# A change to a kernel

A Trainium2 kernel in raw Bass for eight cores. Each change is traced through the code before it is run; then its result is given, and at the end why.

## The inputs

The reference program's inputs, by name, type and shape, before any split over the cores:

~~~text
x: float32 [8, 64, 256]
ctx_768: float32 [8, 1601, 192]
L0_xattn_Wq: float32 [256, 1024]
L0_xattn_Wk: float32 [192, 1024]
L0_xattn_Wv: float32 [192, 1024]
L0_xattn_Wo: float32 [1024, 256]
L0_xattn_bo: float32 [256]
L0_attn_norm_w: float32 [256]
L0_attn_x_proj_w: float32 [144, 256]
L0_attn_dt_proj_w: float32 [256, 16]
L0_attn_dt_proj_b: float32 [256]
L0_attn_A_log: float32 [256, 64]
L0_attn_D: float32 [256]
L0_attn_out_proj_w: float32 [256, 256]
L0_ffn_weight: float32 [256, 256]
L0_ffn_bias: float32 [256]
~~~

## The kernel

This version passes the check below. Parts that the changes do not touch are left out, as marked.

~~~python
from contextlib import ExitStack
import numpy as np
import concourse.bass as bass
import concourse.mybir as mybir
F32 = mybir.dt.float32
F32R = mybir.dt.float32r
I32 = mybir.dt.int32
ALU = mybir.AluOpType
ACT = mybir.ActivationFunctionType
AX = mybir.AxisListType
P = 128
NCORES = 8
NQ, DM = 64, 256
NK, DC = 1601, 192
HEADS, DH = 16, 64
INNER = HEADS * DH
PAIRS = INNER // P
DT = DC - P
STATE, RANK = 64, 16
LN_EPS, RMS_EPS = 1e-5, 1e-6
FP6_MAX, FP6_BLOCK, SCALE_FLOOR = 7.5, 32, 1e-30
ROUND = 1.5 * 2.0 ** 23
KT = -(-NK // P)
KLAST = NK - (KT - 1) * P
NKP = NK + NK % 2
NG = 4
GROUPS = [(-(-KT * g // NG), -(-KT * (g + 1) // NG) - -(-KT * g // NG)) for g in range(NG)]
CHUNKS = [(k * P, min(n * P, NK - k * P)) for k, n in GROUPS]
RH, RW = DC + 2, 2 * DC + 2
PARTS = [(0, 32), (32, 32)]
NP = len(PARTS)
LAST = NP - 1
TILES = HEADS * NQ // P
TILE_PART = [p for p, (_, n) in enumerate(PARTS) for _ in range(HEADS * n // P)]
FIRST_TILE = [HEADS * q0 // P for q0, _ in PARTS]
LAST_TILE = [HEADS * (q0 + n) // P - 1 for q0, n in PARTS]
HEADS_IN = [P // n for _, n in PARTS]
RUNS = []
# ... lines 39 to 43 left out
NS = [512 // n for _, n in PARTS]
SG = [STATE // s for s in NS]
NCH = [2 * s for s in SG]
CH0 = [sum(NCH[:p]) for p in range(NP)]
BC_LOADS = 2
NLAST = PARTS[LAST][1]
K3 = 3 * NLAST
QGROUPS = HEADS // 4
EARLY_Q = -(-HEADS_IN[0] // 4)
Q_BATCHES = [(0, EARLY_Q), (EARLY_Q, EARLY_Q + 1), (EARLY_Q + 1, QGROUPS)]
WARM_UP = 11
PT_BUFS = 4
def tile_groups_needed(t):
    p = TILE_PART[t]
    return -(-HEADS_IN[p] * (t - FIRST_TILE[p] + 1) // 4)
STAGES = {"project": [24], "rc_rep": [24], "b_low": [24], "rs": [25], "dt_bias": [26],
          "dt": [27], "dtx": [27], "dta": [28, 28, 28, 28, 29, 30, 30, 31], "b_diag": [28, 28, 28, 28],
          "dtx_cols": [28], "dtx_low": [28], "decay": [29, 29, 30, 30, 31], "u": [29], "scan": [30]}
POOL_BY_TURNS = [f"{name} {i}" for i in range(4) for name in ("dta", "b_diag")]
TIMETABLE = [(step, k, i, name) for k, (name, at) in enumerate(STAGES.items()) for i, step in enumerate(at)]
TIMETABLE = sorted((step, POOL_BY_TURNS.index(f"{name} {i}") if f"{name} {i}" in POOL_BY_TURNS else -1 if k < 7 else 99, k, i, name)
                   for step, k, i, name in TIMETABLE)
WDT_STEP, XB_STEP = 13, 9
LATE_QK = {4 + k: EARLY_Q + 1 + k for k in range(QGROUPS - EARLY_Q - 1)}
WO_STEPS, OP_STEP = (6, 9), 14
FWQ_STEPS = [step for step in range(7, 4 * TILES) if step % 4 != 2]
def at_step(step):
    return [(0, name, i) for when, _, _, i, name in TIMETABLE if when == step]
def misc_turns():
    turns = []
    for step in range(4 * TILES):
        t, c = step // 4, step % 4
        if t >= 2 and c == 2:
            turns.append(("o", t - 2))
        if t >= 2 and c == 3:
            turns += [("ao", t - 2), ("out", t - 2)]
        for name, when in (("wdt", WDT_STEP), ("xb", XB_STEP), ("project", STAGES["project"][0])):
            if step == when:
                turns.append((name, 0))
    return turns + [("o", TILES - 2), ("ao", TILES - 2), ("out", TILES - 2), ("out", TILES - 1)]
MISC_TURNS = misc_turns()
def dta_on_act(p, i):
    return p == LAST and i in (6, 7)
def dta_on_pool(p, i):
    return not dta_on_act(p, i)
def gate_on_dve(p, i):
    return p == LAST and i >= 4
def chunks_done(where, p, i, yes):
    n = sum(where(pp, ii) == yes for pp in range(p) for ii in range(NCH[pp]))
    return n + sum(where(p, ii) == yes for ii in range(i + 1))
def key_rows(kt):
    return P if kt < KT - 1 else KLAST
def build_program():
    nc = bass.Bass("TRN2", target_bir_lowering=False)
    def din(name, shape):
        return nc.dram_tensor(name, shape, F32, kind="ExternalInput").ap()
# ... lines 100 to 107 left out
    out_d = nc.dram_tensor("out", [NQ, DM], F32, kind="ExternalOutput").ap()
    bc_scratch = nc.dram_tensor("bc_scratch", [P * NQ], F32, kind="Internal").ap()
    es = ExitStack()
    def sb(name, shape, dt=F32):
        return es.enter_context(nc.sbuf_tensor(name, shape, dt))
    def sem(name):
        return es.enter_context(nc.semaphore(name))
# ... lines 115 to 123 left out
    norm_c, dtb_c, D_c = cols[:, 0:2], cols[:, 2:4], cols[:, 4:6]
# ... lines 125 to 142 left out
    NMAX = max(n for _, n in PARTS)
# ... lines 144 to 148 left out
    bc = [sb("bc" + i, [P, n]) for i, n in per_part]
    zdt0 = sb("zdt_part0", [P, 2, PARTS[0][1]])
    sp = [sb("sp" + i, [P, 2, n]) for i, n in per_part]
    dt_ = [sb("dt" + i, [P, 2, n]) for i, n in per_part]
# ... lines 153 to 157 left out
    decay_buf = [sb(f"decay{p}", [P, 2 * STATE * n]) for p, (_, n) in enumerate(PARTS)]
    state_buf = [sb(f"state{p}", [P, 2 * STATE * n]) for p, (_, n) in enumerate(PARTS)]
    bcr_buf = sb("bcr", [P, 2 * STATE * NMAX])
    def scan_view(bufs, p):
        return bufs[p][:].rearrange("p (h s q) -> p h s q", h=2, s=STATE)
    dA = [scan_view(decay_buf, p) for p in range(NP)]
    hs = [scan_view(state_buf, p) for p in range(NP)]
    after_pv = rows[0:K3, :, :].rearrange("p k d -> p (k d)")
    spare = state_buf[LAST]
    b_diag = [[v.rearrange("p (s q) -> p s q", q=NLAST) for v in both] for both in (
        [q[0:K3, k, 0:512] for q in (qpH, qpL) for k in range(2)],
        [after_pv[:, 512 * g:512 * (g + 1)] for g in range(SG[LAST])])]
    b_split = [qpL[0:K3, 0, 512:512 + STATE], after_pv[:, 2048:2048 + STATE]]
    dtx_cols = [qpH[0:K3, 0, 512:512 + 2 * P], after_pv[:, 2112:2112 + 2 * P]]
    rc3, dtx = ([v.rearrange("p (h r q) -> p h r q", h=2, r=3) for v in both] for both in (
        (spare[:, 512:512 + 2 * K3], oraw[:, 2 * STATE:2 * STATE + 2 * K3]),
        (spare[:, 1024:1024 + 2 * K3], prob[:, 1024:1024 + 2 * K3])))
    seed = oraw[:, 0:2 * STATE].rearrange("p (h s) -> p h s", h=2)
    bcr = [(ct[:].bitcast(F32) if p == LAST else bcr_buf)[:, 0:2 * STATE * n].rearrange("p (w s q) -> p w s q", w=2, s=STATE)
           for p, (_, n) in enumerate(PARTS)]
    HW = DM // 2
    fq = [prob[:, HW * i:HW * (i + 1)] for i in range(5)]
    fscale, finv = (sb(n, [P, HW // FP6_BLOCK]) for n in ("fscale", "finv"))
    fsq = prob[:, HW * 5:HW * 6]
    fsum, fve, flog, fguess, fnew = (sb(n, [P, 1]) for n in ("fsum", "fve", "flog", "fguess", "fnew"))
    fqT = sb("fqT", [P, 2, NQ])
    out_sb, out_mean = xb, sb("out_mean", [NQ, 1])
    st, mv, ve0 = sb("st", [NQ, 6]), sb("mv", [NQ, 2]), sb("ve0", [NQ, 1])
    x0log, x0guess, x0rs = (sb(n, [NQ, 1]) for n in ("x0log", "x0guess", "x0rs"))
    xst, xmv = sb("xst", [NQ, 6]), sb("xmv", [NQ, 2])
    wq = decay_buf[0][:, 0:2048].rearrange("p (j k c) -> p j k c", j=QGROUPS, k=2)
    wk = decay_buf[1][:, 0:2048].rearrange("p (j m c) -> p j m c", j=QGROUPS, m=2)
    ctA, ctB = state_buf[0][:, 0:NK], state_buf[1][:, 0:NK]
    raw = bcr_buf[:, 0:KT * DC].rearrange("p (k d) -> p k d", k=KT)
    qd = bcr_buf[:, KT * DC:KT * DC + INNER].rearrange("p (m c) -> p m c", m=PAIRS)
    xp_dt, dtwT = (bcr_buf[0:RANK, KT * DC + INNER + DM * k:KT * DC + INNER + DM * k + DM] for k in range(2))
    fw_tmp = [decay_buf[1][:, 2048 + 2 * DM * i:2048 + 2 * DM * (i + 1)] for i in range(4)]
    bank = [es.enter_context(nc.psum_tensor(f"bank{i}", [P, 512], F32)) for i in range(8)]
    o_bank, misc = bank[6], bank[7]
    Q_BANK, QP_BANK = [bank[4], bank[5], bank[4]], [bank[6 + j % 2] for j in range(QGROUPS)]
    bc_ps = [(bank[0] if p == LAST else misc)[:, 0:n] for p, (_, n) in enumerate(PARTS)]
    z_ps = [(bank[2] if p == LAST else misc)[:, n:3 * n].rearrange("p (h q) -> p h q", h=2) for p, (_, n) in enumerate(PARTS)]
    ms_ps = [misc[:, 3 * n:4 * n] for _, n in PARTS]
    bT_ps = [bank[5][0:K3, 0:STATE] if p == LAST else misc[0:K3, P:P + STATE] for p in range(NP)]
    dtxT_ps = [(bank[0] if p == LAST else misc)[0:K3, 2 * P:4 * P] for p in range(NP)]
    def ps_pair(b, k):
        return b[:, P + 2 * NLAST * k:P + 2 * NLAST * (k + 1)].rearrange("p (h q) -> p h q", h=2)
    rguess1 = ps_pair(misc, 0)
    xw1, xD1 = (ps_pair(bank[0], k) for k in range(2))
    red_ps = [[bank[2 * h][:, 0:256] if p == LAST else bank[1][:, 256 * h:256 * h + 256] for h in range(2)] for p in range(NP)]
    fw_ps, c_ps, out_ps, var_ps, fT_ps = bank[3], bank[4], bank[5], bank[6], bank[1]
    mean_ps = bank[0][0:NQ, 3 * P:3 * P + 1]
    u_ps = [[misc if i == 0 else bank[3] if i % 2 else bank[6] for i in range(NCH[0])],
            [(misc, bank[6], bank[3])[i % 3] for i in range(NCH[LAST])]]
    s_x, s_xb, s_vec = sem("x_loaded"), sem("residual_loaded"), sem("vectors_loaded")
    s_wq = [sem(f"wq_loaded{j}") for j in range(QGROUPS)]
    s_wk = [sem(f"wk_loaded{j}") for j in range(QGROUPS)]
    s_ct = [sem(f"ctx_columns_loaded{c}") for c in range(NG)]
    s_raw = [sem(f"ctx_rows_loaded{g}") for g in range(NG)]
    s_wv, s_wo, s_small, s_fw = (sem(n) for n in ("wv_loaded", "wo_loaded", "small_weights_loaded", "ffn_weight_loaded"))
    s_id0, s_ident, s_const, s_cleared = sem("ident_cleared"), sem("ident_ready"), sem("constants_ready"), sem("constants_cleared")
    s_ve, s_guess, s_x0 = sem("x_variance"), sem("x_rsqrt_guess"), sem("x_normalized")
    s_x0T, s_xT0 = sem("x_transposed"), sem("x_columns_ready")
    s_q, s_qdA, s_qdD = sem("q_summed"), sem("q_low_placed"), sem("q_high_placed")
    s_qp, s_qpH, s_qpL = sem("qprime_summed"), sem("qprime_high"), sem("qprime_low")
    s_ctH, s_ctL, s_ctTh, s_ctT = sem("ctx_high"), sem("ctx_low"), sem("ctx_tail_high"), sem("ctx_tail")
    s_rowH, s_rowL = sem("rows_high"), sem("rows_low")
    s_wdt_mm = sem("dt_weight_summed")
    s_expA, s_negA = sem("exp_a_log"), sem("neg_a")
# ... lines 227 to 233 left out
    s_misc, s_last_oT, s_last_ao = sem("misc_bank_read"), sem("last_oT_copied"), sem("last_ao_copied")
    s_op, s_sq, s_bcp, s_ms, s_zp, s_var, s_var1, s_rsq = (sem(n) for n in (
        "out_projected", "squared", "bc_projected", "mean_square", "dt_projected", "variances", "rms_variance", "rsqrt_guess"))
    s_bc, s_bcst, s_sp = (sem(n) for n in (
        "bc_ready", "bc_stored", "softplus_log"))
    s_z, s_xD, s_dt, s_dtx = ([sem(f"{n}_part{p}") for p in range(NP)] for n in ("dt_folded", "skip_ready", "dt_ready", "dt_x_ready"))
    s_cr = [[sem(f"c_loaded{p}_{k}") for k in range(BC_LOADS)] for p in range(NP)]
    s_decay0 = sem("first_decays_cleared")
    s_dtaP, s_dA, s_dAx = sem("dta_ready_pool"), sem("decay_ready"), sem("state_decay_ready")
    s_rc3 = sem("residual_repeated")
    s_bT, s_bH, s_bL = sem("b_transposed"), sem("b_high"), sem("b_low")
    s_bd, s_xwA = sem("b_spread"), sem("scaled_residual_ready")
    s_dxT, s_dxH, s_dxL = sem("dtx_transposed"), sem("dtx_high"), sem("dtx_low")
    s_seed0, s_seed1, s_seed, s_u = sem("seed_exponent"), sem("seed_decay"), sem("seed_ready"), sem("u_summed")
    s_scan = [sem(f"scan_done_part{p}") for p in range(NP)]
# ... lines 249 to 255 left out
    def wait(eng, s, value):
        if value > 0:
            eng.wait_ge(s, value)
    def linker(eng, s):
        count = [0]
        def mark(ins):
            count[0] += 1
            ins.then_inc(s, 1)
        def sync():
            eng.wait_ge(s, count[0])
        def link(ins):
            mark(ins)
            sync()
        return mark, sync, link
    def chunk(p, i):
        h, g = i // SG[p], i % SG[p]
        return h, g, slice(g * NS[p], (g + 1) * NS[p])
    def tokens(p):
        return slice(PARTS[p][0], PARTS[p][0] + PARTS[p][1])
    def dta_done(p, i):
        return s_dtaP, chunks_done(dta_on_pool, p, i, True)
    def gate_done(p, i):
        on = gate_on_dve(p, i)
        return (s_gD if on else s_gP), chunks_done(gate_on_dve, p, i, on)
    def pt_of(t, g):
        return bank[4 + g % 2] if t < TILES - 1 or g < 2 else bank[g - 2]
    def oT_of(t):
        return misc if t < TILES - 1 else bank[4]
    def o_of(t):
        return o_bank if t < TILES - 1 else bank[2]
    def ao_of(t):
        return misc if t < TILES - 1 else bank[5]
    act_states = [NS[LAST] * i + k for i in range(NCH[LAST]) if dta_on_act(LAST, i) for k in range(NS[LAST])]
    ACT_STATES = [act_states[3 * i:3 * i + 3] if i < 5 else act_states[15:] for i in range(6)]
    def decay_done(p, i):
        if dta_on_act(p, i):
            return s_dAx, act_states.index(NS[p] * i + NS[p] - 1) + 1
        return s_dA, sum(not dta_on_act(pp, ii) for pp in range(p + 1) for ii in range(NCH[pp] if pp < p else i + 1))
    def misc_turn(name, k):
        return MISC_TURNS.index((name, k))
    def qprime_columns(q, j, run):
        p0, count, n = run
        c0 = HEADS * PARTS[p0][0]
        return q[:, :, c0:c0 + HEADS * n * count].rearrange("p k (r c) -> p k r c", r=count)[:, :, :, 4 * n * j:4 * n * (j + 1)]
    def qprime_bank(j, run):
        p0, count, n = run
        c0 = 4 * PARTS[p0][0]
        return QP_BANK[j][:].rearrange("p (k c) -> p k c", k=2)[:, :, c0:c0 + 4 * n * count].rearrange(
            "p k (r c) -> p k r c", r=count)
    def dta(eng, p, i):
        h, g, s = chunk(p, i)
        n = PARTS[p][1] - 1
        return eng.tensor_tensor(dA[p][:, h, s, 1:], dt_[p][:, h, 1:].unsqueeze(1).broadcast_to([P, NS[p], n]),
                                 negA[:, h, s].unsqueeze(2).broadcast_to([P, NS[p], n]), ALU.mult)
    def b_spread(eng, p, g):
        s = slice(g * NS[p], (g + 1) * NS[p])
        return eng.tensor_tensor(b_diag[p][g], b_split[p][:, s].bitcast(F32).unsqueeze(2).broadcast_to([K3, NS[p], NLAST]),
                                 same_token[:].unsqueeze(1).broadcast_to([K3, NS[p], NLAST]), ALU.mult)
    def by_block(v):
        return v.rearrange("p (k e) -> p k e", e=FP6_BLOCK)
    def spread(v, p):
        return v.unsqueeze(1).broadcast_to([P, 2, PARTS[p][1]])
    QUANT_OPS = 13
# ... lines 319 to 351 left out
    with es, nc.Block() as block:
        @block.sync
        def _(sp_):
            sp_.dma_start(x0[:], x_d).then_inc(s_x, 16)
            def load_q(j):
                sp_.dma_start(wq[:, j], wq_d[j]).then_inc(s_wq[j], 16)
                sp_.dma_start(wk[:, j], wk_d[j]).then_inc(s_wk[j], 16)
            def load_columns(c):
                c0, n = CHUNKS[c]
                sp_.dma_start(ctA[:, c0:c0 + n], ctxT_d[0:P, c0:c0 + n]).then_inc(s_ct[c], 16)
                sp_.dma_start(ctB[:, c0:c0 + n], ctxT_d[P:P + 2 * DT, c0:c0 + n]).then_inc(s_ct[c], 16)
            def load_rows(g):
                k0, n = GROUPS[g]
                full = n if k0 + n < KT else n - 1
                src = ctx_d[k0 * P:(k0 + full) * P, :].rearrange("(k p) d -> p k d", k=full)
                sp_.dma_start(raw[:, k0:k0 + full, :], src).then_inc(s_raw[g], 16)
                if full < n:
                    sp_.dma_start(raw[0:KLAST, KT - 1, :], ctx_d[(KT - 1) * P:NK, :]).then_inc(s_raw[g], 16)
# ... lines 370 to 387 left out
            for p, (q0, n) in enumerate(PARTS):
                sp_.wait_ge(s_bc, p + 1)
                mine = bc_scratch[P * q0:P * (q0 + n)]
                sp_.dma_start(mine.rearrange("(s q) -> s q", q=n)[STATE:P], bc[p][STATE:P, :]).then_inc(s_bcst, 16)
                sp_.wait_ge(s_rowL, NG)
                sp_.wait_ge(s_qp, QGROUPS)
# ... lines 394 to 405 left out
        def _(pool):
# ... lines 407 to 440 left out
            link(pool.tensor_tensor(same_token[:], ident[0:K3, 0:NLAST], ident[0:K3, NLAST:2 * NLAST], ALU.add))
            pool.tensor_tensor(same_token[:], same_token[:], ident[0:K3, 2 * NLAST:K3], ALU.add).then_inc(s_const, 1)
            half = PAIRS // len(WO_STEPS)
            for k in range(len(WO_STEPS)):
# ... lines 445 to 448 left out
            pool.wait_ge(s_wmean, len(WO_STEPS) + 2)
            pool.tensor_tensor(opc[:], opT[:], op_mean[:].unsqueeze(2).broadcast_to([P, 2, DM]), ALU.subtract).then_inc(s_opc, 1)
            def tail(p, name, i):
                n = PARTS[p][1]
                rs0, rs1 = rs[p][:, 0, :], rs[p][:, 1, :]
                if name == "project":
                    pool.wait_ge(s_qpL, QGROUPS * len(RUNS))
                    pool.wait_ge(s_ctL, NG)
                    pool.memset(dA[0][:, :, :, 0], 0.0).then_inc(s_decay0, 1)
                    pool.wait_ge(s_sq, 1)
                    pool.tensor_tensor(xw0[:], rc[:, :, tokens(p)], norm_c[:].unsqueeze(2).broadcast_to([P, 2, n]), ALU.mult)
                    mark(pool.tensor_tensor(xD[p][:], rc[:, :, tokens(p)], D_c[:].unsqueeze(2).broadcast_to([P, 2, n]), ALU.mult))
                if name == "rs":
                    tmp, out, guess, v = rnew[:, :, 0:n], rs[p][:], rguess[:, :, 0:n], ve[:, :, 0:n]
                    pool.wait_ge(s_rsq, 1)
                    link(pool.tensor_tensor(tmp, guess, guess, ALU.mult))
                    link(pool.tensor_tensor(tmp, tmp, v, ALU.mult))
                    link(pool.tensor_scalar(tmp, tmp, -0.5, 1.5, ALU.mult, ALU.add))
                    link(pool.tensor_tensor(out, tmp, guess, ALU.mult))
                if name == "dt_bias":
                    pool.wait_ge(s_misc, misc_turn("project", p) + 1)
                    link(pool.tensor_tensor(zdt0[:], zdt0[:], spread(rs1, p), ALU.mult))
                    pool.tensor_tensor(zdt0[:], zdt0[:], dtb_c[:].unsqueeze(2).broadcast_to([P, 2, n]), ALU.add).then_inc(s_z[p], 1)
                    mark(pool.tensor_tensor(wsq0[:], rs1, rs1, ALU.mult))
                    link(pool.tensor_tensor(rms0[:], ve[:, 1, 0:n], rs1, ALU.mult))
                    mark(pool.tensor_tensor(xw0[:], xw0[:], spread(wsq0[:], p), ALU.mult))
                    link(pool.tensor_tensor(rms0[:], rms0[:], rs0, ALU.mult))
                    pool.tensor_tensor(xD[p][:], xD[p][:], spread(rms0[:], p), ALU.mult).then_inc(s_xD[p], 1)
                if name == "dt":
                    pool.wait_ge(s_sp, 1)
                    pool.tensor_tensor(dt_[p][:], dt_[p][:], sp[p][:], ALU.add).then_inc(s_dt[p], 1)
                if name == "dtx":
                    pool.wait_ge(s_dt[p], 1)
                    sync()
                    pool.tensor_tensor(dtx[p], xw0[:].unsqueeze(2).broadcast_to([P, 2, 3, n]),
                                       dt_[p][:].unsqueeze(2).broadcast_to([P, 2, 3, n]), ALU.mult).then_inc(s_dtx[p], 1)
                if name in ("dta", "gate"):
                    h, g, s = chunk(p, i)
                if name == "b_diag":
                    pool.wait_ge(s_const, 2)
                    pool.wait_ge(s_bL, p + 1)
                    b_spread(pool, p, i).then_inc(s_bd, 1)
                if name == "seed_decay":
                    pool.wait_ge(s_o, TILES)
                    pool.wait_ge(s_dt[p], 1)
                    pool.wait_ge(s_negA, 1)
                    pool.tensor_tensor(seed, dt_[p][:, :, 0:1].broadcast_to([P, 2, STATE]), negA[:], ALU.mult).then_inc(s_seed0, 1)
                if name == "seed":
                    pool.wait_ge(s_seed1, 1)
                    pool.wait_ge(s_scan[p - 1], SG[p - 1] * (i + 1))
                    pool.tensor_tensor(seed[:, i], seed[:, i], hs[p - 1][:, i, :, PARTS[p - 1][1] - 1], ALU.mult).then_inc(s_seed, 1)
                if name == "dta" and dta_on_pool(p, i):
                    pool.wait_ge(s_dt[p], 1)
                    pool.wait_ge(s_negA, 1)
                    dta(pool, p, i).then_inc(s_dtaP, 1)
                if name == "gate":
                    pool.wait_ge(s_scan[p], i + 1)
                    pool.wait_ge(s_cr[p][g * BC_LOADS // SG[p]], 16)
                    pool.tensor_tensor(dA[p][:, h, s], hs[p][:, h, s], bcr[p][:, 1, s, :], ALU.mult).then_inc(s_gP, 1)
# ... lines 508 to 531 left out
        def _(act):
# ... lines 533 to 537 left out
            act.wait_ge(s_x0T, 1)
            act.activation(xT0[:].rearrange("p h q -> p (h q)"), bank[5][:, 0:2 * NQ], ACT.Copy).then_inc(s_xT0, 1)
            def place_q(batch):
                b, (j0, j1) = Q_BANK[batch], Q_BATCHES[batch]
                act.wait_ge(s_q, j1)
                act.wait_ge(s_cleared, 1)
                act.activation(qd[0:DH, 2 * j0:2 * j1, 0:NQ],
                               b[0:DH, 0:P * (j1 - j0)].rearrange("p (m q) -> p m q", q=NQ),
                               ACT.Copy, scale=DH ** -0.5).then_inc(s_qdA, j1 - j0)
            def qprime_high(j):
                act.wait_ge(s_qp, j + 1)
                for run in RUNS:
                    act.activation(qprime_columns(qpH, j, run), qprime_bank(j, run), ACT.Copy).then_inc(s_qpH, 1)
            def columns_tail(c):
                c0, n = CHUNKS[c]
                act.wait_ge(s_ct[c], 32)
                act.activation(ctT[:, c0:c0 + n], ctB[:, c0:c0 + n], ACT.Copy).then_inc(s_ctTh, 1)
            def rows_high(g):
                k0, n = GROUPS[g]
                full = n if k0 + n < KT else n - 1
                act.wait_ge(s_raw[g], 16 * (1 + (full < n)))
                last = act.activation(rows[:, k0:k0 + full, 0:DC], raw[:, k0:k0 + full, :], ACT.Copy)
                if full < n:
                    last = act.activation(rows[0:KLAST, KT - 1, 0:DC], raw[0:KLAST, KT - 1, :], ACT.Copy)
                last.then_inc(s_rowH, 1)
            def exp_of_chunk(t, c):
                c0, n = CHUNKS[c]
                act.wait_ge(s_nmax, t + 1)
                wait(act, s_pt, NG * (t - 1) + c + 1)
                act.activation(prob[:, c0:c0 + n], bank[c][:, 0:n], ACT.Exp,
                               bias=nmax[:, t % 2:t % 2 + 1]).then_inc(s_exp, 1)
            def high_of_group(t, g):
                k0, n = GROUPS[g]
                i = NG * t + g
                act.wait_ge(s_pt, i + 1)
                wait(act, s_pv, i + 1 - PT_BUFS)
                act.activation(ptH[i % PT_BUFS][:, 0:n, :], pt_of(t, g)[:, 0:n * P].rearrange("p (n q) -> p n q", n=n),
                               ACT.Copy).then_inc(s_ptH, 1)
            def copy_o(t):
                act.wait_ge(s_pv, NG * (t + 1))
                wait(act, s_o, t)
                act.activation(oraw[:], o_bank[:, 0:RW], ACT.Copy).then_inc(s_oraw, 1)
            def copy_oT(t):
                act.wait_ge(s_oT, t + 1)
                act.activation(oT[:, 0, :], oT_of(t)[:, 0:P], ACT.Copy)
                act.activation(oT[0:DT, 1, :], oT_of(t)[0:DT, P:2 * P], ACT.Copy).then_inc(
                    s_misc if t < TILES - 1 else s_last_oT, 1)
            def copy_ao(t):
                p = TILE_PART[t]
                m0 = (t - FIRST_TILE[p]) * HEADS_IN[p] // 2
                act.wait_ge(s_ao, t + 1)
                act.activation(ao[:, m0:m0 + HEADS_IN[p] // 2, tokens(p)],
                               ao_of(t)[:, 0:DH].rearrange("p (m q) -> p m q", q=PARTS[p][1]), ACT.Copy).then_inc(
                                   s_misc if t < TILES - 1 else s_last_ao, 1)
            def act_decays(batch):
                act.wait_ge(s_dt[LAST], 1)
                act.wait_ge(s_negA, 1)
                for k in ACT_STATES[batch]:
                    h, g, s = chunk(LAST, k // NS[LAST])
                    s0 = s.start + k % NS[LAST]
                    act.activation(dA[LAST][:, h, s0, 1:], dt_[LAST][:, h, 1:], ACT.Exp,
                                   scale=negA[:, h, s0:s0 + 1]).then_inc(s_dAx, 1)
            def tail(p, name, i):
                n = PARTS[p][1]
                x = rc[:, :, tokens(p)]
                if name == "rc_rep":
                    if p < LAST:
                        act.wait_ge(s_sq, 1)
                        act.wait_ge(s_ctT, NG)
                    act.activation(rc3[p], x.unsqueeze(2).broadcast_to([P, 2, 3, n]), ACT.Copy).then_inc(s_rc3, 1)
                if name == "square":
                    act.wait_ge(s_misc, misc_turn("out", LAST_TILE[p]) + 1)
                    act.activation(sq[:, :, 0:n], x, ACT.Square).then_inc(s_sq, 1)
                if name == "rsqrt":
                    act.wait_ge(s_var, p + 1)
                    guess = rguess1 if p == LAST else rguess[:, :, 0:n]
                    link(act.activation(rlog[:, :, 0:n], ve[:, :, 0:n], ACT.Ln))
                    act.activation(guess, rlog[:, :, 0:n], ACT.Exp, scale=-0.5).then_inc(s_rsq, 1)
                if name == "scale":
                    act.wait_ge(s_bc, NP)
                    for scaled, by in ((xw1, norm_c), (xD1, D_c)):
                        for h in range(2):
                            act.activation(scaled[:, h], rc[:, h, tokens(p)], ACT.Copy, scale=by[:, h:h + 1]).then_inc(s_xwA, 1)
                if name == "softplus":
                    act.wait_ge(s_z[p], 1)
                    z = z_ps[p] if p == LAST else zdt0[:]
                    link(act.activation(sp[p][:], z, ACT.Abs))
                    if p < LAST:
                        act.activation(dt_[p][:], z, ACT.Relu)
                    link(act.activation(sp[p][:], sp[p][:], ACT.Exp, scale=-1.0))
                    act.activation(sp[p][:], sp[p][:], ACT.Ln, bias=one_c[:]).then_inc(s_sp, 1)
                if name == "b_high":
                    act.wait_ge(s_bT, p + 1)
                    if p < LAST:
                        act.wait_ge(s_var, p + 1)
                    if p == LAST:
                        act.wait_ge(s_pv, NG * TILES)
                    act.activation(b_split[p], bT_ps[p], ACT.Copy).then_inc(s_bH, 1)
                if name == "seed_decay":
                    act.wait_ge(s_seed0, 1)
                    act.activation(seed, seed, ACT.Exp).then_inc(s_seed1, 1)
                if name == "dtx_low":
                    act.wait_ge(s_dxT, p + 1)
                    act.activation(dtx_cols[p], dtxT_ps[p], ACT.Copy).then_inc(s_dxH, 1)
                if name == "decay" and not dta_on_act(p, i):
                    h, g, s = chunk(p, i)
                    act.wait_ge(*dta_done(p, i))
                    act.activation(dA[p][:, h, s, 1:], dA[p][:, h, s, 1:], ACT.Exp).then_inc(s_dA, 1)
                if name == "fw":
                    act.wait_ge(s_fwT, 1)
                    act.activation(wdT[:].rearrange("p h d -> p (h d)"), fw_ps[:], ACT.Copy).then_inc(s_wdT, 1)
                if name == "ffn_quant":
                    act.wait_ge(s_fv, 1)
                    act.activation(fsq[:], c_ps[:, 0:HW], ACT.Square, accum_out=fsum[:]).then_inc(s_fss, 1)
                    act.wait_ge(s_fve, 1)
                    link(act.activation(flog[:], fve[:], ACT.Ln))
                    act.activation(fguess[:], flog[:], ACT.Exp, scale=-0.5).then_inc(s_frsq, 1)
                if name == "ffn_transpose":
                    act.wait_ge(s_fT, 1)
                    act.activation(fqT[:].rearrange("p h q -> p (h q)"), fT_ps[:, 0:P], ACT.Copy).then_inc(s_fqT, 1)
# ... lines 658 to 663 left out
            for t in range(TILES):
                for c in range(NG):
# ... lines 666 to 721 left out
                    if step == XB_STEP:
                        act.wait_ge(s_xbt, 1)
                        act.activation(xbT[:].rearrange("p h q -> p (h q)"), misc[:, 0:2 * NQ], ACT.Copy).then_inc(s_misc, 1)
            for c in range(1, NG):
                exp_of_chunk(TILES - 1, c)
# ... lines 727 to 750 left out
        def _(dve):
# ... lines 752 to 754 left out
            link(dve.bn_aggr(mv[:], st[:]))
            dve.tensor_scalar(ve0[:], mv[:, 1:2], LN_EPS, None, ALU.add).then_inc(s_ve, 1)
            dve.wait_ge(s_guess, 1)
            def newton(tmp, out, guess, v):
                link(dve.scalar_tensor_tensor(tmp, guess, -0.5, v, ALU.mult, ALU.mult))
                link(dve.tensor_tensor(tmp, tmp, guess, ALU.mult))
                link(dve.scalar_tensor_tensor(out, tmp, 1.5, guess, ALU.add, ALU.mult))
            newton(x0rs[:], x0rs[:], x0guess[:], ve0[:])
            dve.tensor_scalar(x0[:], x0[:], mv[:, 0:1], x0rs[:], ALU.subtract, ALU.mult).then_inc(s_x0, 1)
            def place_q(batch):
                b, (j0, j1) = Q_BANK[batch], Q_BATCHES[batch]
                dve.wait_ge(s_q, j1)
                dve.wait_ge(s_cleared, 1)
                dve.tensor_scalar(qd[DH:P, 2 * j0:2 * j1, NQ:P],
                                  b[DH:P, 0:P * (j1 - j0)].rearrange("p (m q) -> p m q", q=NQ),
                                  DH ** -0.5, None, ALU.mult).then_inc(s_qdD, j1 - j0)
            def qprime_low(j):
                dve.wait_ge(s_qpH, (j + 1) * len(RUNS))
                for run in RUNS:
                    dve.tensor_tensor(qprime_columns(qpL, j, run), qprime_bank(j, run),
                                      qprime_columns(qpH, j, run).bitcast(F32), ALU.subtract).then_inc(s_qpL, 1)
            def columns(c):
                c0, n = CHUNKS[c]
                dve.wait_ge(s_ct[c], 32)
                dve.tensor_copy(ctH[:, c0:c0 + n], ctA[:, c0:c0 + n]).then_inc(s_ctH, 1)
                dve.wait_ge(s_ctH, c + 1)
                dve.tensor_tensor(ctL[:, c0:c0 + n], ctA[:, c0:c0 + n], ctH[:, c0:c0 + n].bitcast(F32),
                                  ALU.subtract).then_inc(s_ctL, 1)
            def chunk_max(t, c):
                _, n = CHUNKS[c]
                dve.wait_ge(s_scores, NG * t + c + 1)
                ins = dve.tensor_reduce(cmax[:, t % 2, c:c + 1], bank[c][:, 0:n], AX.X, ALU.max)
                if c == NG - 1:
                    link(ins)
                    wait(dve, s_exp, NG * (t - 1))
                    dve.tensor_reduce(nmax[:, t % 2:t % 2 + 1], cmax[:, t % 2, :], AX.X, ALU.max,
                                      negate=True).then_inc(s_nmax, 1)
            def low_of_group(t, g):
                k0, n = GROUPS[g]
                i = NG * t + g
                dve.wait_ge(s_ptH, i + 1)
                dve.tensor_tensor(ptL[i % PT_BUFS][:, 0:n, :], pt_of(t, g)[:, 0:n * P].rearrange("p (n q) -> p n q", n=n),
                                  ptH[i % PT_BUFS][:, 0:n, :].bitcast(F32), ALU.subtract).then_inc(s_ptL, 1)
            def normalize_o(t, k):
# ... lines 799 to 808 left out
                if k == 2:
                    dve.wait_ge(s_norm, 2 * t + 2)
                    wait(dve, s_oT, t)
                    dve.scalar_tensor_tensor(osb[:], o[:, 0:DC], rinv[:], olow[:], ALU.mult, ALU.add).then_inc(s_o, 1)
            def add_out(t):
                p = TILE_PART[t]
                n, x = PARTS[p][1], rc[:, :, tokens(p)]
                if t == 0:
                    dve.wait_ge(s_misc, misc_turn("xb", 0) + 1)
                dve.wait_ge(s_op, t + 1)
                before = xbT[:, :, tokens(p)] if t == FIRST_TILE[p] else x
                dve.tensor_tensor(x, misc[:, 0:2 * n].rearrange("p (h q) -> p h q", h=2), before, ALU.add).then_inc(s_misc, 1)
                if t == LAST_TILE[0]:
                    dve.wait_ge(s_misc, misc_turn("out", t) + 1)
                    dve.tensor_tensor(sq[:, :, 0:n], x, x, ALU.mult).then_inc(s_sq, 1)
            def fw_step(k):
                if k == 0:
                    dve.wait_ge(s_fw, 16)
                    dve.wait_ge(s_qp, QGROUPS)
                    dve.wait_ge(s_cleared, 1)
                else:
                    dve.wait_ge(s_fwq, k)
                quantize_op(dve, k, fw[:], *fw_tmp, fw_scale[:], fw_inv[:], fw[:]).then_inc(s_fwq, 1)
            def tail(p, name, i):
                n = PARTS[p][1]
                tok = tokens(p)
                rs0, rs1 = rs[p][:, 0, :], rs[p][:, 1, :]
                if name == "project":
                    dve.wait_ge(s_bcp, p + 1)
                    if p < LAST:
                        dve.wait_ge(s_zp, p + 1)
                    dve.tensor_copy(bc[p][STATE:P, :], bc_ps[p][STATE:P, :]).then_inc(s_bc, 1)
                    dve.wait_ge(s_ms, p + 1)
                    if p == LAST:
                        dve.wait_ge(s_dt[0], 1)
                    dve.tensor_scalar(ve[:, 1, 0:n], ms_ps[p], 1.0 + RMS_EPS, RMS_EPS * LN_EPS, ALU.mult, ALU.add).then_inc(s_var1, 1)
                    dve.tensor_scalar(ve[:, 0, 0:n], ms_ps[p], LN_EPS, None, ALU.add).then_inc(s_var, 1)
                if name == "b_low":
                    low = slice(2 * NLAST, K3)
                    dve.wait_ge(s_bH, p + 1)
                    dve.tensor_tensor(b_split[p][low], bT_ps[p][low], b_split[p][low].bitcast(F32), ALU.subtract).then_inc(s_bL, 1)
                    if p < LAST:
                        dve.tensor_copy(zdt0[:], z_ps[p]).then_inc(s_misc, 1)
                if name == "rs" and p == LAST:
                    dve.wait_ge(s_rsq, p + 1)
                    dve.wait_ge(s_var, p + 1)
                    dve.wait_ge(s_var1, p + 1)
                    newton(rnew[:, :, 0:n], rs[p][:], rguess1, ve[:, :, 0:n])
                if name == "dt_bias" and p == LAST:
                    dve.wait_ge(s_zp, p + 1)
                    link(dve.tensor_tensor(z_ps[p], z_ps[p], spread(rs1, p), ALU.mult))
                    dve.tensor_tensor(z_ps[p], z_ps[p], dtb_c[:].unsqueeze(2).broadcast_to([P, 2, n]), ALU.add).then_inc(s_z[p], 1)
                    dve.wait_ge(s_xwA, 4)
                    mark(dve.tensor_tensor(xw1, xw1, spread(rs1, p), ALU.mult))
                    link(dve.tensor_tensor(xD1, xD1, spread(ve[:, 1, 0:n], p), ALU.mult))
                    mark(dve.tensor_tensor(xw1, xw1, spread(rs1, p), ALU.mult))
                    link(dve.tensor_tensor(xD1, xD1, spread(rs1, p), ALU.mult))
                    dve.tensor_tensor(xD[p][:], xD1, spread(rs0, p), ALU.mult).then_inc(s_xD[p], 1)
                if name == "dt" and p == LAST:
                    dve.wait_ge(s_sp, p + 1)
                    dve.wait_ge(s_z[p], 1)
                    dve.scalar_tensor_tensor(dt_[p][:], z_ps[p], 0.0, sp[p][:], ALU.max, ALU.add).then_inc(s_dt[p], 1)
                if name == "dtx" and p == LAST:
                    dve.wait_ge(s_dt[p], 1)
                    sync()
                    dve.tensor_tensor(dtx[p], xw1.unsqueeze(2).broadcast_to([P, 2, 3, n]),
                                      dt_[p][:].unsqueeze(2).broadcast_to([P, 2, 3, n]), ALU.mult).then_inc(s_dtx[p], 1)
                if name in ("scan", "gate"):
                    h, g, s = chunk(p, i)
                if name == "dtx_low":
                    low = slice(NLAST, 2 * NLAST)
                    dve.wait_ge(s_dxH, p + 1)
                    dve.tensor_tensor(dtx_cols[p][low], dtxT_ps[p][low], dtx_cols[p][low].bitcast(F32), ALU.subtract).then_inc(s_dxL, 1)
                if name == "scan":
                    dve.wait_ge(*decay_done(p, i))
                    if i == 0:
                        dve.wait_ge(s_decay0, p + 1)
                    dve.wait_ge(s_u, CH0[p] + i + 1)
                    flat = hs[p][:, h, s, :].rearrange("p s q -> p (s q)")
                    dve.tensor_tensor_scan(out=flat, data0=dA[p][:, h, s, :].rearrange("p s q -> p (s q)"), data1=u_ps[p][i][:],
                                           initial=0.0, op0=ALU.mult, op1=ALU.add).then_inc(s_scan[p], 1)
                if name == "gate":
                    dve.wait_ge(s_scan[p], i + 1)
                    dve.wait_ge(s_cr[p][g * BC_LOADS // SG[p]], 16)
                    dve.tensor_tensor(dA[p][:, h, s], hs[p][:, h, s], bcr[p][:, 1, s, :], ALU.mult).then_inc(s_gD, 1)
                if name == "bank":
                    dve.wait_ge(s_red, 2 * p + (i + 1 if p == LAST else 2))
                    mark(dve.tensor_reduce(ysum[p][:, i, :], red_ps[p][i].rearrange("p (k q) -> p q k", q=n), AX.X, ALU.add))
                if name == "mean":
                    dve.wait_ge(s_mean, 1)
                    mark(dve.tensor_tensor(out_mean[:], mean_ps, xmv[:, 0:1], ALU.add))
                if name == "y":
                    sync()
                    dve.tensor_tensor(yT[:, :, tok], ysum[p][:], spread(rs1, p), ALU.mult).then_inc(s_y, 1)
                if name == "ffn_quant":
                    def q(k):
                        return quantize_op(dve, k, c_ps[:, 0:HW], fq[0], fq[1], fq[2], fq[3], fscale[:], finv[:], fq[4], fnew[:])
# ... lines 906 to 915 left out
                    dve.wait_ge(s_fvar, 1)
                    dve.tensor_scalar(fve[:], var_ps[:, 0:1], LN_EPS, None, ALU.add).then_inc(s_fve, 1)
                    sync()
                    mark(q(7))
# ... lines 920 to 929 left out
                if name == "ffn_out":
                    dve.wait_ge(s_fo, 1)
                    dve.scalar_tensor_tensor(out_sb[:], out_ps[0:NQ, 0:DM], out_mean[:], bias_r[:], ALU.add, ALU.add).then_inc(s_sum, 1)
            place_q(0)
            for c in range(NG // 2):
# ... lines 935 to 940 left out
            for t in range(TILES):
                for c in range(NG):
# ... lines 943 to 962 left out
                    if step == XB_STEP - 2:
                        dve.wait_ge(s_xb, 16)
                        dve.wait_ge(s_vec, 16 * 3)
                        link(dve.tensor_tensor(xb[:], xb[:], bo_r[:], ALU.add))
                        link(dve.bn_stats(xst[:], xb[:]))
                        link(dve.bn_aggr(xmv[:], xst[:]))
# ... lines 969 to 973 left out
                    if step in FWQ_STEPS[:QUANT_OPS]:
                        fw_step(FWQ_STEPS.index(step))
                    for p, name, i in at_step(step):
                        tail(p, name, i)
            tail(0, "scan", 1)
            low_of_group(TILES - 1, 0)
            low_of_group(TILES - 1, 1)
            for k in range(3):
                normalize_o(TILES - 2, k)
            low_of_group(TILES - 1, 2)
            low_of_group(TILES - 1, 3)
            tail(0, "scan", 2)
            tail(0, "scan", 3)
            for k in range(3):
                normalize_o(TILES - 1, k)
            tail(0, "scan", 4)
            add_out(TILES - 2)
            add_out(TILES - 1)
            tail(0, "scan", 5)
            for name in ("project", "b_low", "rs", "dt_bias", "dt", "dtx"):
                tail(LAST, name, 0)
            tail(0, "scan", 6)
            tail(LAST, "dtx_low", 0)
            tail(LAST, "scan", 0)
            tail(0, "scan", 7)
            tail(LAST, "scan", 1)
            tail(LAST, "scan", 2)
            tail(LAST, "scan", 3)
            tail(LAST, "scan", 4)
            tail(LAST, "mean", 0)
            for i in range(5, 8):
                tail(LAST, "scan", i)
            for i in range(4, 8):
                tail(LAST, "gate", i)
            for i in range(2):
                tail(0, "bank", i)
            tail(0, "y", 0)
            for i in range(2):
                tail(LAST, "bank", i)
            tail(LAST, "y", 0)
            tail(LAST, "ffn_quant", 0)
            tail(LAST, "ffn_out", 0)
        @block.tensor
        def _(pe):
            pe.wait_ge(s_ident, 1)
            for _ in range(WARM_UP):
                pe.matmul(misc[:, 0:P], ident[:], ident[:], start=True, stop=True)
            pe.wait_ge(s_x0, 1)
            for k in range(2):
                last = pe.transpose(bank[5][:, NQ * k:NQ * k + NQ], x0[:, P * k:P * k + P], ident[0:NQ, 0:NQ])
            last.then_inc(s_x0T, 1)
            pe.wait_ge(s_xT0, 1)
            def project_q(batch):
                b, (j0, j1) = Q_BANK[batch], Q_BATCHES[batch]
                for j in range(j0, j1):
                    pe.wait_ge(s_wq[j], 16)
                    for m in range(2):
                        c = P * (j - j0) + NQ * m
                        o = b[:, c:c + NQ]
                        pe.matmul(o, wq[:, j, 0, P * m:P * m + P], xT0[:, 0, :], start=True, stop=False)
                        last = pe.matmul(o, wq[:, j, 1, P * m:P * m + P], xT0[:, 1, :], start=False, stop=True)
                last.then_inc(s_q, j1 - j0)
# ... lines 1036 to 1050 left out
            def scores(t, c):
# ... lines 1052 to 1062 left out
                H, L = ([q[:, k, P * t:P * t + P] for k in range(2)] for q in (qpH, qpL))
# ... lines 1064 to 1074 left out
            def transpose_group(t, g):
                k0, n = GROUPS[g]
                pe.wait_ge(s_exp, NG * t + g + 1)
                if t < TILES - 1 or g < 2:
                    wait(pe, s_ptL, NG * t + g - 1)
                for k in range(n):
                    m = key_rows(k0 + k)
                    last = pe.transpose(pt_of(t, g)[0:m, k * P:k * P + P], prob[:, (k0 + k) * P:(k0 + k) * P + m], ident[:])
                last.then_inc(s_pt, 1)
# ... lines 1084 to 1104 left out
            def transpose_o(t):
                pe.wait_ge(s_o, t + 1)
                if t < TILES - 1:
                    wait(pe, s_misc, misc_turn("o", t))
                if t == TILES - 3:
                    pe.wait_ge(s_scan[0], 1)
                pe.transpose(oT_of(t)[:, 0:P], osb[:, 0:P], ident[:])
                pe.transpose(oT_of(t)[0:DT, P:2 * P], osb[:, P:DC], ident[:]).then_inc(s_oT, 1)
# ... lines 1113 to 1122 left out
                def head(k):
                    c = ((t - FIRST_TILE[p]) * HEADS_IN[p] + k) * DH
                    o = ao_of(t)[DH * (k % 2):DH * (k % 2) + DH, n * (k // 2):n * (k // 2) + n]
                    return slice(c, c + DH), o, slice(n * k, n * k + n)
# ... lines 1127 to 1146 left out
            def tail(p, name, i):
                n = PARTS[p][1]
                tok = tokens(p)
                if name == "project":
# ... lines 1151 to 1153 left out
                    for k in range(2):
                        last = pe.matmul(bc_ps[p][STATE:P, :], xpT[:, k, STATE:P], rc[:, k, tok], start=k == 0, stop=k == 1)
                    last.then_inc(s_bcp, 1)
                    pe.wait_ge(s_sq, p + 1)
                    for k in range(2):
# ... lines 1159 to 1180 left out
                if name == "rows":
                    pe.wait_ge(s_bL, NP)
                    for h in range(2):
                        pe.matmul(c_ps[NQ * h:NQ * h + NQ, 0:HW], rc[:, h, :], ident[:], start=True, stop=False)
                        pe.matmul(out_ps[0:NQ, HW * h:HW * h + HW], rc[:, h, :], ident[:], start=h == 0, stop=False)
                if name == "mean":
                    pe.wait_ge(s_dxL, NP)
                    for m in range(PAIRS):
                        last = pe.matmul(mean_ps, ao[:, m, :], wo_mean[:, m:m + 1], start=m == 0, stop=m == PAIRS - 1)
# ... lines 1190 to 1217 left out
                if name == "reduce":
# ... lines 1219 to 1223 left out
                    if p == LAST and i == half[0]:
                        pe.wait_ge(s_dtx[p], 1)
                        pe.wait_ge(s_dxL, NP)
                    pe.wait_ge(*gate_done(p, i))
                    for s0 in range(s.start, s.stop, per):
# ... lines 1229 to 1235 left out
                if name == "y_proj":
                    pe.wait_ge(s_opc, 1)
                    pe.wait_ge(s_y, NP)
                    for h in range(2):
                        for f in range(2):
# ... lines 1241 to 1358 left out
    def halves(w):
        w = np.asarray(w)
        return w.reshape(2, P, -1).transpose(1, 0, 2)
# ... lines 1362 to 1387 left out
~~~

## The check

Each version is built for the chip and then run in the instruction-level simulator with its race detector on. The run must end, and the outputs must be finite and agree with the reference within bounds. A version can fail by a data race, a semaphore race, a deadlock, NaN or inf, wrong values, a read of memory that it has not written, or a refusal by the build. The simulator fills memory that was never written with NaN and refuses most reads of bytes that still belong to an earlier tile.

## Change 1, to the kernel above

~~~diff
--- before.py
+++ after.py
@@ -202,7 +202,7 @@
     dtxT_ps = [(bank[0] if p == LAST else misc)[0:K3, 2 * P:4 * P] for p in range(NP)]
     def ps_pair(b, k):
         return b[:, P + 2 * NLAST * k:P + 2 * NLAST * (k + 1)].rearrange("p (h q) -> p h q", h=2)
-    rguess1 = ps_pair(misc, 0)
+    rguess1, zabs1 = (ps_pair(misc, k) for k in range(2))
     xw1, xD1 = (ps_pair(bank[0], k) for k in range(2))
     red_ps = [[bank[2 * h][:, 0:256] if p == LAST else bank[1][:, 256 * h:256 * h + 256] for h in range(2)] for p in range(NP)]
     fw_ps, c_ps, out_ps, var_ps, fT_ps = bank[3], bank[4], bank[5], bank[6], bank[1]
@@ -620,10 +620,13 @@
                             act.activation(scaled[:, h], rc[:, h, tokens(p)], ACT.Copy, scale=by[:, h:h + 1]).then_inc(s_xwA, 1)
                 if name == "softplus":
                     act.wait_ge(s_z[p], 1)
-                    z = z_ps[p] if p == LAST else zdt0[:]
-                    link(act.activation(sp[p][:], z, ACT.Abs))
-                    if p < LAST:
-                        act.activation(dt_[p][:], z, ACT.Relu)
+                    if p == LAST:
+                        for h in range(2):
+                            mark(act.activation(sp[p][:, h], zabs1[:, h], ACT.Abs, bias=dtb_c[:, h:h + 1]))
+                        sync()
+                    else:
+                        link(act.activation(sp[p][:], zdt0[:], ACT.Abs))
+                        act.activation(dt_[p][:], zdt0[:], ACT.Relu)
                     link(act.activation(sp[p][:], sp[p][:], ACT.Exp, scale=-1.0))
                     act.activation(sp[p][:], sp[p][:], ACT.Ln, bias=one_c[:]).then_inc(s_sp, 1)
                 if name == "b_high":
@@ -834,15 +837,15 @@
                 tok = tokens(p)
                 rs0, rs1 = rs[p][:, 0, :], rs[p][:, 1, :]
                 if name == "project":
-                    dve.wait_ge(s_bcp, p + 1)
                     if p < LAST:
                         dve.wait_ge(s_zp, p + 1)
-                    dve.tensor_copy(bc[p][STATE:P, :], bc_ps[p][STATE:P, :]).then_inc(s_bc, 1)
                     dve.wait_ge(s_ms, p + 1)
                     if p == LAST:
                         dve.wait_ge(s_dt[0], 1)
                     dve.tensor_scalar(ve[:, 1, 0:n], ms_ps[p], 1.0 + RMS_EPS, RMS_EPS * LN_EPS, ALU.mult, ALU.add).then_inc(s_var1, 1)
                     dve.tensor_scalar(ve[:, 0, 0:n], ms_ps[p], LN_EPS, None, ALU.add).then_inc(s_var, 1)
+                    dve.wait_ge(s_bcp, p + 1)
+                    dve.tensor_copy(bc[p][STATE:P, :], bc_ps[p][STATE:P, :]).then_inc(s_bc, 1)
                 if name == "b_low":
                     low = slice(2 * NLAST, K3)
                     dve.wait_ge(s_bH, p + 1)
@@ -856,17 +859,18 @@
                     newton(rnew[:, :, 0:n], rs[p][:], rguess1, ve[:, :, 0:n])
                 if name == "dt_bias" and p == LAST:
                     dve.wait_ge(s_zp, p + 1)
-                    link(dve.tensor_tensor(z_ps[p], z_ps[p], spread(rs1, p), ALU.mult))
-                    dve.tensor_tensor(z_ps[p], z_ps[p], dtb_c[:].unsqueeze(2).broadcast_to([P, 2, n]), ALU.add).then_inc(s_z[p], 1)
+                    dve.tensor_tensor(zabs1, z_ps[p], spread(rs1, p), ALU.mult).then_inc(s_z[p], 1)
+                    mark(dve.tensor_tensor(z_ps[p], z_ps[p], spread(rs1, p), ALU.mult))
                     dve.wait_ge(s_xwA, 4)
-                    mark(dve.tensor_tensor(xw1, xw1, spread(rs1, p), ALU.mult))
+                    link(dve.tensor_tensor(xw1, xw1, spread(rs1, p), ALU.mult))
+                    mark(dve.tensor_tensor(z_ps[p], z_ps[p], dtb_c[:].unsqueeze(2).broadcast_to([P, 2, n]), ALU.add))
+                    link(dve.tensor_tensor(xw1, xw1, spread(rs1, p), ALU.mult))
+                if name == "skip":
                     link(dve.tensor_tensor(xD1, xD1, spread(ve[:, 1, 0:n], p), ALU.mult))
-                    mark(dve.tensor_tensor(xw1, xw1, spread(rs1, p), ALU.mult))
                     link(dve.tensor_tensor(xD1, xD1, spread(rs1, p), ALU.mult))
                     dve.tensor_tensor(xD[p][:], xD1, spread(rs0, p), ALU.mult).then_inc(s_xD[p], 1)
                 if name == "dt" and p == LAST:
                     dve.wait_ge(s_sp, p + 1)
-                    dve.wait_ge(s_z[p], 1)
                     dve.scalar_tensor_tensor(dt_[p][:], z_ps[p], 0.0, sp[p][:], ALU.max, ALU.add).then_inc(s_dt[p], 1)
                 if name == "dtx" and p == LAST:
                     dve.wait_ge(s_dt[p], 1)
@@ -992,8 +996,9 @@
             tail(0, "scan", 5)
             for name in ("project", "b_low", "rs", "dt_bias", "dt", "dtx"):
                 tail(LAST, name, 0)
+            tail(LAST, "skip", 0)
+            tail(LAST, "dtx_low", 0)
             tail(0, "scan", 6)
-            tail(LAST, "dtx_low", 0)
             tail(LAST, "scan", 0)
             tail(0, "scan", 7)
             tail(LAST, "scan", 1)
~~~

### Trace

1. Hunks in order.
 - `rguess1, zabs1 = (ps_pair(misc, k) ...)`: with NLAST = 32, `rguess1` is `misc[:, 128:192]` and the new `zabs1` is `misc[:, 192:256]`, bank 7.
 - ACT `softplus`: for LAST it reads `zabs1` with bias `dtb_c[:, h:h+1]` in two marked operations and a sync. Part 0 is unchanged in effect.
 - DVE `project`: for both parts, the `bc` copy and its `s_bcp` wait move behind the two `ve` writes (`s_var1`, `s_var`).
 - DVE `dt_bias` LAST: `zabs1` is written and raises `s_z`; the multiply and bias add on `z_ps` (bank 2) come later; `xw1` (bank 0) is multiplied twice; the `xD1` work goes to a new `skip`.
 - DVE `dt`: its wait on `s_z[p]` is removed.
 - DVE order: `skip` and `dtx_low` now follow `dtx` and precede `tail(0, "scan", 6)`.

2. Is the new softplus value right? `zabs1` holds z·rs1, and ACT computes func(scale·in + bias), so Abs gives |z·rs1 + dtb| per half. `sp[p][:, h]` is [P, 32] and matches `zabs1[:, h]`. The bias is a [P, 1] column in SBUF and the input is fp32 in PSUM, both legal. `mark` twice then `sync()` covers both halves before Exp reads `sp`.

3. Who writes `zabs1` before the read? The DVE multiply writes it and raises `s_z[p]`; ACT opens with `act.wait_ge(s_z[p], 1)`. Can PE's u for LAST chunk 0, also in misc, overwrite it early? That u needs `dtx_cols[LAST]`, which needs dtx, then `s_dt`, then `s_sp`, and `s_sp` follows the Abs. The chain closes it. During the Abs, DVE works in banks 2 and 0, not in misc.

4. Does `dt` still see finished `z_ps` after losing its wait? The order is: `zabs1` from z; `mark` z·rs1; `link` xw1, which syncs on the z multiply; `mark` z + dtb; `link` xw1, which syncs on the add. Then `dt` waits on `s_sp` and reads `z_ps`. The final `link` closes it. The first `xw1` multiply is synced before the second, and the second before `dtx`.

5. `project`, LAST. `ms_ps` is `misc[:, 96:128]` and `bc_ps` is `bank[0][:, 0:32]`. After `s_var`, ACT writes `rguess1` in misc while DVE copies from bank 0. ACT `scale` writes bank 0, but only after `act.wait_ge(s_bc, NP)`. That pair is ordered.

6. `project`, part 0. Here `bc_ps[0]` is `misc[:, 0:32]`, read on partitions 64 to 127, and `bT_ps[0]` is `misc[0:96, 128:192]`. ACT `b_high` waits on `s_bT` and, for p < LAST, on `s_var, p + 1`, then reads `bT_ps`. Before the change the bc copy stood ahead of the instruction that raises `s_var`. Now the copy follows it:
 `... ms_ps[p], LN_EPS ...).then_inc(s_var, 1)`, then `dve.wait_ge(s_bcp, p + 1)`, then the copy.
 `s_var` = 1 therefore no longer says that DVE has left misc. Both accesses touch quadrant 2 (partitions 64 to 95) of bank 7. The Trainium skill's PSUM page counts ScalarE read against VectorE read on one bank and quadrant as a collision. Could another edge help? `s_bT` comes from PE in left-out lines, and the ACT call order at step 24 and after is also left out. An ACT `rsqrt` ahead of `b_high` would delay it but would wait only on `s_var` as well. No printed line orders the pair.

7. `skip` against PE. After `dtx` raises `s_dtx[LAST]`, DVE at once runs three operations on `xD1` = `bank[0][:, 192:256]`. What does `s_dtx` release? The PE transpose of dtx, whose target is `dtxT_ps[LAST]` = `bank[0][0:K3, 256:512]`, partitions 0 to 95. Before the change every `xD1` access stood ahead of `dtx` on DVE and was linked, or its reader preceded `dtx`. `s_dtx` then covered bank 0. Now two reads-and-writes and one read of `xD1` follow it. The bytes differ, but bank and quadrants 0 to 2 are the same, so a PE write can meet a DVE read or write. ACT's `dtx_low`, after `s_dxT`, then reads bank 0 too, with no wait on `s_xD`.

8. Is there a closing wait for step 7? The transpose's PE lines are left out. The printed waits on `s_dxL, NP` at `mean` and at `reduce` guard later uses of bank 0, because `dtx_low` on DVE follows `skip`. They do not guard the transpose, which feeds `dtx_low`. On ACT, `dtx_low` waits only for `s_dxT, p + 1`. Unless an unseen PE wait on `s_xD[LAST]` precedes the transpose, nothing separates them. Elsewhere this kernel does fence by bank: `act.wait_ge(s_bc, NP)` stands ahead of writes to `xw1`/`xD1`, whose bytes are disjoint from `bc_ps[LAST]`.

9. Do the values survive in step 7? The transposes write other columns, and a clear of written-bits alters no data, so in a byte-only view `xD1` stays right. `ve[:, 1]` and `rs` are not rewritten before `skip`. The defect is the bank overlap, not a wrong formula.

10. Can `dtx_low` before `scan 6` deadlock? DVE waits on `s_dxH` from ACT, which waits on `s_dxT` from PE. Part 0's u 6 and 7 use banks 6 and 3, freed by scans 4 and 5, both earlier on DVE. LAST's u 1 in bank 6 needs scan 6, but it comes after `dxL` in data order. A PE reduce of chunk 6 placed before the transpose would block; that order is left out, so no fault is shown.

11. Semaphore counts: `s_z[1]` still gets one increment, `s_xD[1]` one and `s_bc` one per part. `mark` totals match their syncs on each engine. No shared count changes meaning.

12. Weighing. Arithmetic, links, space and legality hold. Two fences by bank were lost: `s_dtx[LAST]` no longer covers DVE's `xD1` work in bank 0 while PE and then ACT use it, and `s_var` no longer covers the part 0 bc copy in misc. The part 0 pair is met first in time, but it is two reads and may be spaced by ACT's own work. The bank 0 pair starts as soon as `s_dtx` is raised and involves a PE write, so it is the stronger one. Unseen PE waits could rescue it. The forecast is a PSUM bank conflict.

Verdict before the run: it fails with a data race (chance of passing: 36 in 100).

### Result

The version failed with a data race.

~~~text
PsumBankConflict: PSUM bank conflict (core 0): Activation READ(bank7) and the earlier DVE READ(bank7) both use PSUM bank 7, partitions 64-95, and nothing orders them: the earlier instruction is DVE instruction #112 and engine Activation is only synchronized with DVE instructions through #111.
Prior Instruction I-973 : DVE TensorCopy out=[dt.float32@bc_part0_set+2048:[[32, 64], [1, 32]]] in=[dt.float32@bank7_set+32768:[[512, 64], [1, 32]]]  update:S[bc_ready]++1
Current Instruction I-534 : ACT Activation out=[dt.float32r@qpL_set+512:[[2048, 96], [1, 64]]] in=[dt.float32@bank7_set+128:[[512, 96], [1, 64]], 0, 1, 0] func=ActivationFunctionType.Copy  update:S[b_high]++1
~~~

## Trying a fix

Step 6 found it: DVE #112 is the part 0 `bc` copy, and ACT's `b_high` is ordered only through #111, the `s_var` write. `b_high` must wait for `s_bc` instead. Step 7's bank 0 overlap is mended too: `skip` must precede `dtx`, whose `s_dtx` likely releases PE.

~~~diff
--- before.py
+++ after.py
@@ -633,5 +633,5 @@
                     act.wait_ge(s_bT, p + 1)
                     if p < LAST:
-                        act.wait_ge(s_var, p + 1)
+                        act.wait_ge(s_bc, p + 1)
                     if p == LAST:
                         act.wait_ge(s_pv, NG * TILES)
@@ -995,7 +995,6 @@
             add_out(TILES - 1)
             tail(0, "scan", 5)
-            for name in ("project", "b_low", "rs", "dt_bias", "dt", "dtx"):
+            for name in ("project", "b_low", "rs", "dt_bias", "skip", "dt", "dtx"):
                 tail(LAST, name, 0)
-            tail(LAST, "skip", 0)
             tail(LAST, "dtx_low", 0)
             tail(0, "scan", 6)
~~~

The new wait covers DVE through the `bc` copy and so both `ve` writes before it. Its later increment comes from the same DVE stream, so the count is safe. `skip` now ends before `s_dtx` rises, and uses bank 0 while ACT reads bank 7. No count or space changes. The remaining risk is a left-out line that relied on `s_var` for LAST's copy, or on `s_z` for bank 2. Passing is likely. Chance of passing: 83 in 100.

The patched version passed the check.

The run confirms that the version as patched passes the check; it was not run on a chip. The `b_high` hunk cures the fault. "must wait for `s_bc`" and "`skip` must precede `dtx`" are too strong: part 0's copy ahead of `s_var`, or a PE wait on `s_xD[LAST]`, would order the pairs too. The `skip` hunk rests on left-out PE lines and is not proven alone. It gives up running `skip` after `dtx`.

## Why change 1 failed

The deciding rule is in the message and in the Trainium skill's PSUM page: accesses by two engines to one bank and quadrant must be ordered, reads against reads included. In the kernel before change 1 part 0's copy stood ahead of the `s_var` increment, so the wait of `b_high` covered it. By that page an overlap on a chip raises `PSUM_COLLISION` and mostly gives the readers wrong data, so a chip is exposed whenever the two reads coincide.

The trace in hindsight. The forecast was right. Step 6 found the fault, though step 12 leaned more on bank 0.

Step 12 goes wrong where it ranks. It plays down the part 0 pair because "it is two reads and may be spaced by ACT's own work", and so calls the bank 0 pair "the stronger one". Neither point weakens the part 0 pair: reads count against reads, and the detector judges order, not spacing. The reported pair is that one, in bank 7.

The doubt of steps 7 and 8, the PE transpose in bank 0 against `skip`, rested on left-out PE lines and the result does not settle it: no run tested it alone. In the patched version `skip` precedes `dtx` on DVE, so `s_dtx` covers it again. Since that version keeps `dtx_low` before `scan 6` and passed, step 10's doubt about a deadlock is settled in the simulator.

To carry over. When a PSUM access moves behind the increment that another engine waits on, look for that engine's accesses to the same bank and quadrant after the wait, and check that something else orders them, even if both are reads of different columns.
